# A change to a kernel

A Trainium2 kernel in raw Bass. Each change is traced through the code before it is run; then its result is given, and at the end why.

## The inputs

From the reference program:

~~~python
kernel_name = 'mk_gnn_resnorm_d2_gnn_r16_554ca6'
~~~

The reference program's inputs, by name, type and shape:

~~~text
x: float32 [6250, 256]
src: int32 [100000]
dst: int32 [100000]
edge_type_3: int32 [100000]
node_type_4: int32 [6250]
L0_gnn_W: float32 [256, 256]
L1_gnn_W_Q: float32 [3, 4, 8, 32, 32]
L1_gnn_W_K: float32 [3, 4, 8, 32, 32]
L1_gnn_W_V: float32 [3, 4, 8, 32, 32]
L1_gnn_W_E: float32 [3, 3, 8, 32, 32]
L1_gnn_mu: float32 [3, 8, 3]
L1_gnn_Wo: float32 [3, 256, 256]
L1_gnn_bo: float32 [3, 256]
L1_gnn_ln1_g: float32 [3, 256]
L1_gnn_ln1_b: float32 [3, 256]
L1_gnn_ln2_g: float32 [3, 256]
L1_gnn_ln2_b: float32 [3, 256]
L1_gnn_w1: float32 [3, 256, 1024]
L1_gnn_b1: float32 [3, 1024]
L1_gnn_w2: float32 [3, 1024, 256]
L1_gnn_b2: float32 [3, 256]
L1_gnn_out_g: float32 [256]
L1_gnn_out_b: float32 [256]
~~~

## The kernel

This version passes the check below. Parts that the changes do not touch are left out, as marked.

~~~python
import concourse.bass as bass
from concourse import mybir
from contextlib import ExitStack
F32 = mybir.dt.float32
I32 = mybir.dt.int32
BF16 = mybir.dt.bfloat16
U8 = mybir.dt.uint8
ALU = mybir.AluOpType
ACT = mybir.ActivationFunctionType
AX = mybir.AxisListType
PE_ENGINE = mybir.EngineType.PE
DVE_ENGINE = mybir.EngineType.DVE
ACT_ENGINE = mybir.EngineType.Activation
P = 128
N, E, D = 6250, 100000, 256
LAYERS, HEADS, HD = 3, 8, 32
NODE_TYPES, EDGE_TYPES = 4, 3
HIDDEN = 4 * D
WINDOWS = 50
FILLED = -(-N // P)
NPAD = WINDOWS * P
TYPE_STEP = 8192
NOWHERE = 8191
TILES = 16
# ... lines 25 to 28 left out
RING = 16
TURNS = PAIRS // RING
ROUNDS = BLOCKS // 2
TRIO = [k % 3 for k in range(RING - 1)] + [1]
TRIO_BACK = [next(d for d in range(1, RING) if TRIO[k - d] == TRIO[k]) for k in range(RING)]
assert E // P + WINDOWS <= NT and N <= TYPE_STEP and NPAD < NOWHERE and NT % (2 * TILES) == 0 and TURNS % 2 == 0 and ROUNDS == TURNS
CHUNKS = -(-(NT + 1) // P)
# ... lines 36 to 39 left out
SOFT_EPS = 1e-10
UHEAD = HD + 1
# ... lines 42 to 47 stand in the diff
LOT = 8
LOT_DUOS = LOT // 2
# ... lines 50 to 55 left out
CROSS = 2 * TILES + 1
REC_CARRY = REC_CROSS + 2 * CROSS
REC = REC_CARRY + 1
def need(eng, sem, value):
    if isinstance(value, int) and value <= 0:
        return
    eng.wait_ge(sem, value)
# ... lines 63 to 66 left out
    eng.nop(nofuse=True)
def end_phase(nc, sems):
    engines = (nc.sync, nc.scalar, nc.vector, nc.tensor)
    for k, s in enumerate(sems):
        engines[k % len(engines)].sem_clear(s)
    nc.all_engine_barrier()
IN_RANGE = "windows are clamped to 0..WINDOWS-1 where the words are computed"
def load_words(nc, row, engine, start, tops):
# ... lines 75 to 80 stand in the diff
PE_TOPS = [ROW_TOP] * LOT + [SUM_TOP] * 2 * LOT
RSQRT_SIGNALS = 11
SEED = 0x5F3759DF
def reciprocal_sqrt(v, value, root, bits, half, done, count):
    at = [count]
    def then(inst):
        at[0] += 1
        inst.then_inc(done, 1)
        v.wait_ge(done, at[0])
    then(v.tensor_single_scalar(bits, value.bitcast(I32), 1, ALU.arith_shift_right))
    then(v.tensor_scalar(root.bitcast(I32), bits, -1.0, float(SEED), ALU.mult, ALU.add))
    for _ in range(3):
        then(v.tensor_tensor(half, value, root, ALU.mult))
        then(v.scalar_tensor_tensor(out=half, in0=half, scalar=-0.5, in1=root, op0=ALU.mult, op1=ALU.mult))
        then(v.scalar_tensor_tensor(out=root, in0=half, scalar=1.5, in1=root, op0=ALU.add, op1=ALU.mult))
class Shared:
    pass
def constants(nc, g):
# ... lines 99 to 111 stand in the diff
            def _(sp):
                sp.wait_ge(cleared, 1)
                sp.dma_start(type_rows[0:whole, :],
# ... lines 115 to 125 stand in the diff
                nc.gpsimd.memset(g.tile_hot[:], 1.0).then_inc(made, 1)
                pool.wait_ge(made, 2)
                nc.gpsimd.affine_select(out=g.ident[:], in_=g.ident[:], compare_op=ALU.not_equal, fill=1.0,
                                        base=0, pattern=[[-1, P]], channel_multiplier=1).then_inc(made, 1)
                nc.gpsimd.affine_select(out=g.tile_hot[:], in_=g.tile_hot[:], compare_op=ALU.is_ge, fill=0.0,
                                        base=0, pattern=[[-HEADS, TILES]], channel_multiplier=1).then_inc(made, 1)
                pool.wait_ge(made, 4)
                nc.gpsimd.affine_select(out=g.tile_hot[:], in_=g.tile_hot[:], compare_op=ALU.is_ge, fill=0.0,
                                        base=HEADS - 1, pattern=[[HEADS, TILES]],
                                        channel_multiplier=-1).then_inc(made, 1)
                nc.gpsimd.iota(g.iota[:], [[1, P]], 0, 0, allow_small_or_imprecise_dtypes=True)
                nc.gpsimd.iota(diff[:], [[-1, P]], P, 1).then_inc(made, 1)
            @block.vector
            def _(v):
                v.memset(type_rows[:], 0).then_inc(cleared, 1)
                v.memset(g.zeros_b[:], 0.0)
                v.memset(g.ones[:], 1.0)
                v.memset(g.zeros[:], 0.0)
                v.memset(g.sums[:, (N // P) * D:], 0.0)
                v.wait_ge(made, 6)
                v.tensor_single_scalar(diff[:], diff[:], HEADS - 1, ALU.bitwise_and).then_inc(masks, 1)
                v.wait_ge(masks, 1)
# ... lines 148 to 160 stand in the diff
            return ctx.enter_context(nc.sbuf_tensor(name, shape, dt))
        def sem(name):
            s = ctx.enter_context(nc.semaphore(name))
            sems.append(s)
            return s
        sems = []
        lists = CHUNKS * P
        CHUNK = 5
# ... lines 169 to 180 left out
        probed_rows = sb("ix_probed_rows", [P, P], I32)
        probed_f = sb("ix_probed_f", [P, P])
        probed_low = sb("ix_probed_low", [P, P])
# ... lines 184 to 191 stand in the diff
        base = sb("ix_base", [P, CHUNKS], I32)
        wdiag = sb("ix_wdiag", [P, CHUNKS, P])
# ... lines 194 to 211 left out
        deg_rows = sb("ix_deg_rows", [P, CHUNKS * P])
# ... lines 213 to 218 left out
        cleared, iotas, loaded, loaded_rest, packed, tabled, rowed = (
            sem("ix_cleared"), sem("ix_iotas"), sem("ix_loaded"), sem("ix_loaded_rest"), sem("ix_packed"),
            sem("ix_tabled"), sem("ix_rowed"))
# ... lines 222 to 227 stand in the diff
            g.listed_in, sem("ix_place_ready"), sem("ix_place_turned"), sem("ix_minus_ready"), sem("ix_kv_ready"),
# ... lines 229 to 232 left out
            sem("ix_deg_turned"), sem("ix_deg_rows_ready"), sem("ix_deg_ready"), sem("ix_scales_ready"))
# ... lines 234 to 240 stand in the diff
        tail = E // P - full * P
        rest = E % P
        with nc.Block() as block:
            @block.sync
            def _(sp):
# ... lines 246 to 252 left out
                sp.wait_ge(loaded, 48)
# ... lines 254 to 259 left out
                for w0 in range(0, whole, 2 * CHUNK):
# ... lines 261 to 276 stand in the diff
                nc.gpsimd.iota(limit_row[:], [[P, WINDOWS]], P, 0, allow_small_or_imprecise_dtypes=True)
                nc.gpsimd.iota(limit_col[:], [[0, 1]], P, P, allow_small_or_imprecise_dtypes=True)
                nc.gpsimd.iota(tile_iota[:], [[P, CHUNKS]], 0, 1, allow_small_or_imprecise_dtypes=True).then_inc(iotas, 1)
                pool.wait_ge(rowed, 16)
                pool.wait_ge(probe_ready, 1)
                nc.gpsimd.indirect_dma_start(probed_rows[:], None, g.dst_d, bass.IndirectOffsetOnAxis(probe[:], 0)).then_inc(probed, 16)
                pool.wait_ge(tabled, 48)
                pool.wait_ge(base_ready, 1)
                for c in range(CHUNKS):
                    nc.gpsimd.indirect_dma_start(listed[:, c, :], None, g.pack_d[0:E // P + 1, :],
                                                 bass.IndirectOffsetOnAxis(base_row[:, c:c + 1], 0)).then_inc(listed_in, 16)
            @block.tensor
            def _(t):
                t.wait_ge(low_ready, 1)
                for c in range(CHUNKS):
                    mm = t.matmul(ps[0:WINDOWS, 0, K_COL], low[:, c, :], g.ones[:, 0:1], start=c == 0, stop=c == CHUNKS - 1)
# ... lines 293 to 298 stand in the diff
                mm.then_inc(wrow_spread, 1)
# ... lines 300 to 304 left out
                def histogram(r, b):
                    t.wait_ge(hot_made, r + 1)
                    need(t, degs_copied, r - 1)
                    for u in range(HIST):
                        mm = t.matmul(ps[:, (1, 6)[b], u:u + 1], hot[:, b, :, u], ones_b[:, 0:1], start=True, stop=True)
# ... lines 310 to 317 left out
                for c in range(CHUNKS):
# ... lines 319 to 327 stand in the diff
                for rows, bank in ((src_f, 6), (kv_f, 2)):
                    for c in range(CHUNKS):
                        tr = t.transpose(ps[:, bank + c // 4, (c % 4) * P:(c % 4 + 1) * P], rows[:, c, :], g.ident[:])
                    tr.then_inc(idx_turned, 1)
            @block.scalar
            def _(act):
                for k, (start, stop) in enumerate(((0, 512), (512, lists))):
                    act.wait_ge(place_turned, k + 1)
                    act.activation(minus_place_b[:, start:stop], ps[:, 2 + k, 0:stop - start], ACT.Copy, scale=-1.0).then_inc(minus_ready, 1)
                    act.activation(g.minus_place[:, start:stop], ps[:, 2 + k, 0:stop - start], ACT.Copy, scale=-1.0).then_inc(minus_ready, 1)
                act.wait_ge(deg_turned, 1)
                act.copy(deg_rows[:, 0:512], ps[:, 4, :])
                act.copy(deg_rows[:, 512:lists], ps[:, 5, 0:lists - 512]).then_inc(deg_rows_ready, 1)
                act.wait_ge(x_in, 16 * (-(-whole // (2 * CHUNK)) + 1))
# ... lines 342 to 348 stand in the diff
                    act.copy(idx[:, 0:512], ps[:, bank, :])
                    act.copy(idx[:, 512:NT], ps[:, bank + 1, 0:NT - 512])
            @block.vector
            def _(v):
                steps = [0]
                def then(inst):
                    steps[0] += 1
                    inst.then_inc(vec, 1)
                    v.wait_ge(vec, steps[0])
# ... lines 358 to 369 left out
                shape = [P, CHUNKS, WINDOWS]
# ... lines 371 to 375 left out
                v.scalar_tensor_tensor(out=pack[:], in0=pack[:], scalar=float(P), in1=low_bits[:], op0=ALU.mult, op1=ALU.add).then_inc(packed, 1)
# ... lines 377 to 381 left out
                then(v.tensor_scalar(probed_low[:], probed_f[:], limit_col[:], None, ALU.is_lt))
                then(v.tensor_reduce(count_col[:], probed_low[:], AX.X, ALU.add))
# ... lines 384 to 397 stand in the diff
                then(v.tensor_tensor(mask[:], work[:, TEND, None, :].to_broadcast(shape),
                                     tile_iota[:, :, None].to_broadcast(shape), ALU.is_le))
                PAST, WIN, AT, BASE, WIN_P, BEYOND, WIN_NEXT, LIVE = range(8)
# ... lines 401 to 408 left out
                v.tensor_single_scalar(base_row[:], base[:], 7, ALU.arith_shift_right).then_inc(base_ready, 1)
                for k, shift in enumerate(SHIFTS):
                    v.tensor_single_scalar(shift_bits[:, k], base[:], shift, ALU.bitwise_and)
# ... lines 412 to 423 stand in the diff
                for k, shift in enumerate(SHIFTS):
                    width = P + shift - 1
                    then(v.copy_predicated(listed[:, :, 0:width], shift_bits[:, k, :, None].to_broadcast([P, CHUNKS, width]),
# ... lines 427 to 434 left out
                def hots(r, b):
# ... lines 436 to 454 left out
                then(v.tensor_single_scalar(unpacked[:], unpacked[:], 7, ALU.arith_shift_right))
                v.tensor_single_scalar(type_i[:], unpacked[:], TYPE_STEP.bit_length() - 1, ALU.arith_shift_right)
                then(v.tensor_single_scalar(low_bits[:], unpacked[:], TYPE_STEP - 1, ALU.bitwise_and))
# ... lines 458 to 466 stand in the diff
                v.scalar_tensor_tensor(out=g.dis[:], in0=work[:, DEG], scalar=0.0, in1=work[:, ROOT],
                                       op0=ALU.is_gt, op1=ALU.mult).then_inc(scales_ready, 1)
                v.wait_ge(scales_ready, 1)
# ... lines 470 to 476 stand in the diff
                v.tensor_scalar(key_row[:], key_row[:], -1.0, None, ALU.add).then_inc(key_row_ready, 1)
                v.memset(g.before[:, 0:1], 1.0)
                v.tensor_scalar(g.before[:, 1:BLOCKS], wrow[:, TILES - 1:NT - 1:TILES], -float(P), 1.0, ALU.mult, ALU.add)
# ... lines 480 to 580 left out
        def sb(name, shape, dt=F32):
            return ctx.enter_context(nc.sbuf_tensor(name, shape, dt))
        def sem(name):
            s = ctx.enter_context(nc.semaphore(name))
            sems.append(s)
            return s
        sems = []
        rows = sb("gc_rows", [P, RING * 2 * D])
# ... lines 589 to 593 left out
        staged, placed, hot_ready, summed, evacuated, cleared = (
            sem("gc_staged"), sem("gc_placed"), sem("gc_hot_ready"), sem("gc_summed"), sem("gc_evacuated"),
            sem("gc_cleared"))
# ... lines 597 to 605 left out
        ends_ready, crossed, vec, rec_ready, stored = (
            sem("br_ends"), sem("br_crossed"), sem("br_vec"), sem("br_rec"), sem("br_stored"))
# ... lines 608 to 642 left out
            def _(pool):
                def fetch(k, j, index):
                    nc.gpsimd.indirect_dma_start(
                        rows[:, (2 * k + j) * D:(2 * k + j + 1) * D], None, g.xs_d,
                        bass.IndirectOffsetOnAxis(index, 0)).then_inc(g.landed[k], 16)
                gather_tiles(nc, pool, g.idx_x, stage, staged, (summed,), fetch)
# ... lines 649 to 733 left out
                    def then(inst):
                        signals[0] = signals[0] + 1
                        inst.then_inc(vec, 1)
                        v.wait_ge(vec, signals[0])
# ... lines 738 to 823 left out
STEPS = WINDOWS // 2
# ... lines 825 to 829 left out
def node_steps(eng, emit, peeled=2, after=2):
# ... lines 831 to 839 left out
def two_windows(dram, n):
    return dram[bass.ds(2 * P * n, 2 * P), :].rearrange("(a p) c -> p a c", a=2)
BATCH = 10
BATCHES = -(-FILLED // BATCH)
def batch_of(k):
    return range(BATCH * k, min(BATCH * (k + 1), FILLED))
def step_of(n):
    return range(2 * n, 2 * n + windows_of(n))
def windows_in(dram, some):
    return dram[some[0] * P:(some[-1] + 1) * P, :].rearrange("(w p) c -> p w c", p=P)
# ... lines 850 to 869 left out
def gcn_nodes(nc, g):
    with ExitStack() as ctx:
        def sb(name, shape, dt=F32):
            return ctx.enter_context(nc.sbuf_tensor(name, shape, dt))
        def sem(name):
            s = ctx.enter_context(nc.semaphore(name))
            sems.append(s)
            return s
# ... lines 878 to 881 left out
        at = sb("gn_at", [P, 2, 2, 2, P])
        m = MomentTiles(sb, "gn", BATCH)
        w_in = sem("gn_w_in")
        x_in = [sem(f"gn_x_in{k}") for k in range(BATCHES)]
        scaled, turned, copied, mixed, added, vec, scales_ready, normed, normed_too, stored = (
            sem("gn_scaled"), sem("gn_turned"), sem("gn_copied"), sem("gn_mixed"), sem("gn_added"), sem("gn_vec"),
            sem("gn_scales_ready"), sem("gn_normed"), sem("gn_normed_too"), sem("gn_stored"))
        MIX_BANKS, PER_BATCH, LAG_NORM = 4, BATCH // 2, 7
        SHARED = STEPS - 3
        ps = g.ps
        pj = Projection(nc, g, 0, sb, sem, 6)
        pj.rows = lambda n, b: y[:, bass.ds(n, 1)].rearrange("p a c -> p (a c)")
        with nc.Block() as block:
            @block.sync
            def _(sp):
# ... lines 897 to 903 stand in the diff
                    sp.wait_ge(normed, min(PER_BATCH * (k + 1), SHARED))
                    if k == BATCHES - 1:
                        sp.wait_ge(normed_too, STEPS - SHARED)
                    for dram in (g.x_d, g.x1_d):
                        sp.dma_start(windows_in(dram, some), y[:, some[0]:some[-1] + 1]).then_inc(stored, 16)
                pj.store_all(sp)
                sp.wait_ge(stored, 32 * BATCHES)
            @block.tensor
            def _(t):
# ... lines 913 to 919 left out
                def mix(n):
                    t.wait_ge(copied, n + 1)
                    need(t, added, n - MIX_BANKS + 1)
                    for k in range(windows_of(n)):
                        for c in range(2):
                            mm = t.matmul(ps[:, 2 + n % MIX_BANKS, k * D:(k + 1) * D], at[:, n % 2, k, c, :], w[:, c, :],
# ... lines 926 to 937 left out
                t.wait_ge(added, STEPS)
                pj.multiply_first(t)
                pj.multiply(t)
            @block.scalar
            def _(act):
                def scale(n):
# ... lines 944 to 950 stand in the diff
                    need(act, mixed, n - 1)
                    width = 2 * windows_of(n) * P
                    act.copy(at[:, n % 2].rearrange("p w c n -> p (w c n)")[:, 0:width], ps[:, n % 2, 0:width]).then_inc(copied, 1)
                def normalize(n):
                    batch = n // PER_BATCH
                    act.wait_ge(scales_ready, batch + 1)
                    for win in step_of(n):
                        at_scale = win % BATCH
                        d = act.activation(y[:, win], y[:, win], ACT.Identity, bias=m.shift[:, batch % 2, at_scale:at_scale + 1],
                                           scale=m.rstd[:, batch % 2, at_scale:at_scale + 1])
# ... lines 961 to 984 left out
            def _(pool):
                pj.set_ones(pool)
                pool.wait_ge(normed, 1)
                pj.mask(pool, 0, 0)
                pj.mask(pool, 0, 1)
                with pool.Fori(1, SHARED) as i:
                    pool.wait_ge(normed, i + 1)
                    pj.mask(pool, i, 0)
                    pj.mask(pool, i, 1)
                pool.wait_ge(normed_too, STEPS - SHARED)
                with pool.Fori(SHARED, pj.TURNS - 1) as i:
                    pj.mask(pool, i, 0)
                    pj.mask(pool, i, 1)
                pj.mask(pool, pj.TURNS - 1, 0)
            @block.vector
            def _(v):
# ... lines 1001 to 1006 left out
                def scales(k):
                    statistics(PER_BATCH * (k + 1) - 1).then_inc(vec, 1)
                    signals[0] += 1
                    v.wait_ge(vec, signals[0])
                    need(v, normed, PER_BATCH * (k - 1))
                    norm_scales(v, m, k % 2, slice(0, len(batch_of(k))), vec, signals[0], scales_ready)
                    signals[0] += SCALE_SIGNALS - 1
# ... lines 1014 to 1020 stand in the diff
                        statistics(n - 1)
                    if n % PER_BATCH == PER_BATCH - 1:
                        scales(n // PER_BATCH)
# ... lines 1024 to 1035 left out
class Projection:
# ... lines 1037 to 1040 left out
        def sb(name, shape):
            return stage_sb(name + ("_next" if weight_bank == 3 else ""), shape)
# ... lines 1043 to 1055 left out
        self.stored = [sem(f"pj_stored{b}") for b in range(2)]
        self.ones_set = sem("pj_ones_set")
        self.masked, self.turned, self.copied, self.mixed, self.out_v, self.out_k = (
            sem("pj_masked"), sem("pj_turned"), sem("pj_copied"), sem("pj_mixed"), sem("pj_out_v"), sem("pj_out_k"))
    def bank(self, b, k):
        return self.g.ps[:, 2 + 3 * b + k, 0:len(self.BANK_HEADS[k]) * self.WIDTH].rearrange("p (h o e) -> p h o e", o=PROJ, e=HD)
    def load_weights(self, sp):
# ... lines 1063 to 1066 left out
        sp.dma_start(self.mu[:].rearrange("p h t -> p (h t)"),
                     g.mu[of].rearrange("a h t -> a (h t)").to_broadcast([P, HEADS * EDGE_TYPES])).then_inc(self.k_in, 16)
        for t in range(NODE_TYPES):
            rows = slice(t * HD, (t + 1) * HD)
            for dram, dest in ((g.w_q, self.w[rows, :, 0, :]), (g.w_v, self.w[rows, :, 1, :])):
                sp.dma_start(dest, dram[of, t].rearrange("a h d e -> (a d) h e")).then_inc(self.w_in, 16)
    def store_all(self, sp):
        g = self.g
# ... lines 1075 to 1082 stand in the diff
                             .to_broadcast([P, EDGE_TYPES, UROW])).then_inc(self.stored[b], 16)
        store(0)
# ... lines 1085 to 1087 left out
        for b in range(2):
            sp.wait_ge(self.stored[b], 32 * (self.TURNS - b))
# ... lines 1090 to 1094 left out
    def mix_weights(self, t):
        t.wait_ge(self.kt_copied, 1)
        for h in range(HEADS):
            mm = t.matmul(self.g.ps[:, self.weight_bank + h // 4, (h % 4) * EDGE_TYPES * HD:(h % 4 + 1) * EDGE_TYPES * HD],
# ... lines 1099 to 1107 left out
    def mix(self, t, n, b):
# ... lines 1109 to 1111 left out
        for k, heads in enumerate(self.BANK_HEADS):
            for h in heads:
                mm = t.matmul(self.bank(b, k)[:, h - heads[0]], self.xmt[:, b, h, :], self.w[:, h], start=True, stop=True)
# ... lines 1115 to 1152 left out
        shape = [P, HEADS, NODE_TYPES, HD]
# ... lines 1154 to 1189 left out
SPLIT = 7
HRING = 4
WRING = 4
# ... lines 1193 to 1197 left out
        def sb(name, shape):
            return ctx.enter_context(nc.sbuf_tensor(name + tag, shape, F32))
# ... lines 1200 to 1203 left out
        self.rows = sb("nw_rows", [P, 6, D])
        self.loaded = ctx.enter_context(nc.semaphore("nw_loaded"))
def attention_edges(nc, g, layer, nw):
    with ExitStack() as ctx:
        def sb(name, shape, dt=F32):
            return ctx.enter_context(nc.sbuf_tensor(name + g.tag, shape, dt))
        def sem(name):
            s = ctx.enter_context(nc.semaphore(name))
            sems.append(s)
            return s
# ... lines 1214 to 1241 left out
        (t_cast, h_cast, stepped, multiplied, scored, weighed, weighed_too, evacuated, cleared) = (
            sem("at_t_cast"), sem("at_h_cast"), sem("at_stepped"), sem("at_multiplied"), sem("at_scored"),
            sem("at_weighed"), sem("at_weighed_too"), sem("at_evacuated"), sem("at_cleared"))
# ... lines 1245 to 1248 left out
        ps = g.ps
# ... lines 1250 to 1320 left out
            def _(pool):
                def fetch(k, j, index):
                    nc.gpsimd.indirect_dma_start(
                        kv[:, 2 * k + j, :], None, g.tab_d.rearrange("t n c -> (t n) c"),
                        bass.IndirectOffsetOnAxis(index, 0)).then_inc(g.landed[k], 16)
                gather_tiles(nc, pool, g.idx_kv, stage, staged, (weighed, weighed_too), fetch)
# ... lines 1327 to 1559 left out
def attention_nodes(nc, g, layer, nw, following=None):
    with ExitStack() as ctx:
        def sb(name, shape, dt=F32):
            return ctx.enter_context(nc.sbuf_tensor(name + g.tag, shape, dt))
        def sem(name):
            s = ctx.enter_context(nc.semaphore(name))
            sems.append(s)
            return s
        sems = []
        wo, w1, w2, b1_row, rows, w_in = nw.wo, nw.w1, nw.w2, nw.b1_row, nw.rows, nw.loaded
# ... lines 1570 to 1572 left out
        some = sb("an_some", [P, 2, 2, HEADS])
        part = sb("an_part", [P, 2, 2, HEADS])
        a = sb("an_a", [P, 2, 2, D])
        at = sb("an_at", [P, 2, 2, P])
# ... lines 1577 to 1581 left out
        last = following is None
        scratch = NormTiles(sb, "an", 8 if last else 4)
        JOINT = JOINT_SIGNALS + last
        peeled, after = (4, 3) if last else (2, 2)
# ... lines 1586 to 1591 left out
        x_in = [sem(f"an_x_in{b}") for b in range(2)]
        stored = [sem(f"an_stored{b}") for b in range(2)]
# ... lines 1594 to 1602 left out
        ps = g.ps
        if last:
# ... lines 1605 to 1610 left out
            fin = sb("an_fin", [P, 2, 2, D])
# ... lines 1612 to 1623 left out
        with nc.Block() as block:
            @block.sync
            def _(sp):
                def emit(n, b, i):
# ... lines 1628 to 1634 left out
                    if last and isinstance(n, int) and n == 1:
                        for k, dram in enumerate((g.out_g, g.out_b)):
                            sp.dma_start(fin_rows[:, k, :], dram.rearrange("(a d) -> a d", a=1).to_broadcast([P, D])).then_inc(fin_rows_in, 16)
                    if last and real(n - 2):
                        need(sp, first_biased, n - 3)
                        if windows_of(n - 2) == 2 if isinstance(n, int) else True:
                            sp.dma_start(first[:, b], two_windows(g.x1_d, n - 2)).then_inc(first_in[b], 16)
                        else:
                            sp.dma_start(first[:, b, 0], g.x1_d[2 * P * (n - 2):2 * P * (n - 2) + P, :]).then_inc(first_in[b], 16)
# ... lines 1644 to 1650 stand in the diff
                        pj.load_weights(sp)
                    if pj and isinstance(n, int) and n == STEPS - 1:
                        sp.wait_ge(stored[0], 16)
                        for w in range(2):
                            sp.dma_start(pj_x[:, w, :], g.x_d[w * P:(w + 1) * P, :]).then_inc(pj_x_in[w], 16)
# ... lines 1656 to 1663 stand in the diff
                t.transpose(ps[:, 2, 0:HC], b1_row[:], g.ident[0:HC, 0:HC]).then_inc(b1_turned, 1)
                t.wait_ge(b1_copied, 1)
                def emit(n, b, i):
# ... lines 1667 to 1672 left out
                    if real(n - 2):
                        t.wait_ge(activated, HC * (n - 1) - 2)
                        need(t, vec2, CHAIN2 * (n - 3) + 1)
                        for w in range(windows_of(n - 2) if isinstance(n, int) else 2):
                            for c in range(HC):
                                if w == 0 and c == HC - 2:
                                    t.wait_ge(activated, HC * (n - 1))
                                mm = t.matmul(ps[:, 7, w * D:(w + 1) * D], ht[:, c, w * P:(w + 1) * P], w2[:, c, :],
# ... lines 1681 to 1719 left out
            def _(act):
# ... lines 1721 to 1723 left out
                def second(n):
# ... lines 1725 to 1728 left out
                    for k in range(2):
                        d = act.activation(zn[:, k], y[:, 2 + k], ACT.Identity, bias=scratch.shift[:, 2 + k:3 + k],
                                           scale=scratch.rstd[:, 2 + k:3 + k])
                    d.then_inc(vec2, 1)
                def emit(n, b, i):
                    if last and real(n - 4):
                        act.wait_ge(scaled, JOINT * n)
                        need(act, gained3, n - 5)
                        for k in range(2):
                            d = act.activation(z3[:, b, k], out[:, b, k], ACT.Identity, bias=scratch.shift[:, 4 + k:5 + k],
                                               scale=scratch.rstd[:, 4 + k:5 + k])
# ... lines 1740 to 1746 stand in the diff
                        d.then_inc(final, 1)
                    if real(n):
                        act.wait_ge(a_turned, n + 1)
                        need(act, attended, n)
                        act.copy(at[:].rearrange("p w c n -> p (w c n)"), ps[:, 0, :]).then_inc(a_copied, 1)
# ... lines 1752 to 1912 left out
def gnn_kernel(nc, ins, out):
    g = Shared()
    (g.x, g.src, g.dst, g.edge_type, g.node_type, g.gcn_w, g.w_q, g.w_k, g.w_v, g.w_e, g.mu, g.wo, g.bo, g.ln1_g,
     g.ln1_b, g.ln2_g, g.ln2_b, g.w1, g.b1, g.w2, g.b2, g.out_g, g.out_b) = ins
# ... lines 1917 to 1922 stand in the diff
    g.tab_d = dram("kv_table", (EDGE_TYPES, FILLED * P, SLOT))
    g.hot_d = dram("hot_rows", (BLOCKS, P, DUOS * GROUP), U8)
# ... lines 1925 to 1929 left out
    with ExitStack() as ctx:
        def sb(name, shape, dt=F32):
            return ctx.enter_context(nc.sbuf_tensor(name, shape, dt))
        g.ps = ctx.enter_context(nc.psum_tensor("ps", [P, 8, 512], F32))
        g.ident = sb("ident", [P, P])
        g.minus_ident = sb("minus_ident", [P, P])
        g.iota = sb("iota", [P, P])
        g.ones = sb("ones", [P, P])
        g.zeros = sb("zeros", [P, D])
# ... lines 1939 to 1957 stand in the diff
        g.tag = ""
# ... lines 1959 to 1983 left out
~~~

## The check

Each version is built for the chip and then run in the instruction-level simulator with its race detector on. The run must end, and the outputs must be finite and agree with the reference within bounds. A version can fail by a data race, a semaphore race, a deadlock, NaN or inf, wrong values, a read of memory that it has not written, or a refusal by the build. The simulator fills memory that was never written with NaN and refuses most reads of bytes that still belong to an earlier tile. The race detector takes semaphore waits and drains, with what follows from them, as order. Queue order serves between TensorE's matmuls and transposes, except in the row-tile case below; on another engine it does not order a compute instruction's write after an earlier compute instruction's read, whatever the distance. It also counts as data races, when nothing orders them, two engines on one PSUM bank and 32-partition quadrant, reads included; two matmuls from different row tiles of one tiling mode into one bank and quadrant; and two Pool instructions in which different Q7 cores both read or both write the same 16 partitions, the cores being counted from each operand's start partition. A wait on an engine's compute instruction covers its earlier compute instructions. Most reads of SBUF or PSUM bytes last written under another tensor's name are refused, padding included.

## Change 1, to the kernel above

~~~diff
--- before.py
+++ after.py
@@ -42,6 +42,9 @@
 UROW = HEADS * UHEAD
 SLOT = D + UROW
 ROWS = WINDOWS + 2
+RANKED = N // P
+ORDER_LAST = 60000.0
+assert RANKED == FILLED - 1 == WINDOWS - 2 and (E // P + WINDOWS) * 64 + WINDOWS < ORDER_LAST
 FIRST_ROW, ZERO_ROW, UNREAD_ROW = ROWS, ROWS + 2, ROWS + 3
 SUM_BANK, SUM_BANKS = 4, 4
 MARKS = CHUNKS * P // TILES
@@ -75,6 +78,14 @@
     _, words = nc.values_load_multi_w_load_instructions(
         row[0:1, bass.ds(start, len(tops))], [engine], skip_runtime_bounds_check_because=IN_RANGE)
     return [nc.s_assert_within(w, 0, top, skip_runtime_bounds_check_because=IN_RANGE) for w, top in zip(words, tops)]
+def whole_window_row(nc, g, eng, at):
+    _, (row,) = nc.values_load_multi_w_load_instructions(
+        g.window_rows[0:1, bass.ds(at, 1)], [eng.engine], skip_runtime_bounds_check_because=IN_RANGE)
+    return nc.s_assert_within(row, 0, (RANKED - 1) * P, skip_runtime_bounds_check_because=IN_RANGE)
+def window_row(nc, g, eng, at):
+    _, (row,) = nc.values_load_multi_w_load_instructions(
+        g.window_rows[0:1, bass.ds(at, 1)], [eng.engine], skip_runtime_bounds_check_because=IN_RANGE)
+    return nc.s_assert_within(row, 0, RANKED * P, skip_runtime_bounds_check_because=IN_RANGE)
 SUM_TOP = (SUM_BANK + SUM_BANKS - 1) * 512
 ROW_TOP = UNREAD_ROW * UROW
 EVAC_TOPS = [SUM_TOP] * LOT + [ROW_TOP] * LOT
@@ -99,13 +110,10 @@
     with ExitStack() as ctx:
         diff = ctx.enter_context(nc.sbuf_tensor("diff", [P, P], I32))
         type_rows = ctx.enter_context(nc.sbuf_tensor("type_rows", [WINDOWS, P], I32))
-        type_rows_f = ctx.enter_context(nc.sbuf_tensor("type_rows_f", [WINDOWS, P], F32))
-        type_col = ctx.enter_context(nc.sbuf_tensor("type_col", [P, WINDOWS], F32))
         made = ctx.enter_context(nc.semaphore("const_made"))
         masks = ctx.enter_context(nc.semaphore("const_masks"))
         cleared = ctx.enter_context(nc.semaphore("const_cleared"))
         loaded = ctx.enter_context(nc.semaphore("const_loaded"))
-        turned = ctx.enter_context(nc.semaphore("const_turned"))
         whole = N // P
         with nc.Block() as block:
             @block.sync
@@ -115,11 +123,6 @@
                              g.node_type[0:whole * P].rearrange("(w p) -> w p", p=P)).then_inc(loaded, 16)
                 sp.dma_start(type_rows[whole:whole + 1, 0:N - whole * P],
                              g.node_type[whole * P:N].rearrange("(w p) -> w p", w=1)).then_inc(loaded, 16)
-            @block.tensor
-            def _(t):
-                t.wait_ge(made, 6)
-                t.wait_ge(masks, 3)
-                t.transpose(g.ps[:, 0, 0:WINDOWS], type_rows_f[:], g.ident[0:WINDOWS, 0:WINDOWS]).then_inc(turned, 1)
             @block.gpsimd
             def _(pool):
                 nc.gpsimd.memset(g.ident[:], 0.0).then_inc(made, 1)
@@ -148,13 +151,8 @@
                 v.tensor_single_scalar(g.same_head[:], diff[:], 0, ALU.is_equal).then_inc(masks, 1)
                 v.tensor_scalar(g.minus_ident[:], g.ident[:], -1.0, None, ALU.mult)
                 v.wait_ge(loaded, 32)
-                v.tensor_copy(type_rows_f[:], type_rows[:]).then_inc(masks, 1)
-                v.wait_ge(turned, 1)
-                v.tensor_copy(type_col[:], g.ps[:, 0, 0:WINDOWS]).then_inc(masks, 1)
-                v.wait_ge(masks, 4)
-                for k in range(NODE_TYPES):
-                    v.tensor_scalar(g.type_hot[:, :, k], type_col[:], float(k), None, ALU.is_equal)
-        end_phase(nc, [made, masks, cleared, loaded, turned])
+                v.tensor_copy(g.type_rows_f[:], type_rows[:])
+        end_phase(nc, [made, masks, cleared, loaded])
 def index_tiles(nc, g):
     with ExitStack() as ctx:
         def sb(name, shape, dt=F32):
@@ -184,8 +182,16 @@
         count_col = sb("ix_count_col", [P, 1])
         end_col = sb("ix_end_col", [P, 1])
         end_diag = sb("ix_end_diag", [P, WINDOWS])
-        work = sb("ix_work", [P, 12, WINDOWS])
-        ints = sb("ix_ints", [P, WINDOWS], I32)
+        work = sb("ix_work", [P, 16, WINDOWS])
+        ints = sb("ix_ints", [P, 2, WINDOWS], I32)
+        diagonal = sb("ix_diagonal", [P, 5, WINDOWS])
+        cols = sb("ix_cols", [P, 5])
+        smaller = sb("ix_smaller", [P, WINDOWS])
+        rank_col = sb("ix_rank_col", [P, 1])
+        ranked = sb("ix_ranked", [P, WINDOWS])
+        by_rank = sb("ix_by_rank", [P, 4, WINDOWS])
+        type_col = sb("ix_type_col", [P, WINDOWS])
+        real_window_hot = sb("ix_real_window_hot", [P, CHUNKS, WINDOWS])
         mask = sb("ix_mask", [P, CHUNKS, WINDOWS])
         window_hot = sb("ix_window_hot", [P, CHUNKS, WINDOWS])
         tv = sb("ix_tile_values", [P, 8, CHUNKS])
@@ -222,6 +228,7 @@
         low_ready, low_counted, probe_ready, probed, end_ready, end_spread = (
             sem("ix_low_ready"), sem("ix_low_counted"), sem("ix_probe_ready"), g.probed, sem("ix_end_ready"),
             sem("ix_end_spread"))
+        ranks_ready, ranks_spread = sem("ix_ranks_ready"), sem("ix_ranks_spread")
         vec, base_ready, wdiag_ready, wrow_spread, wrow_copied = (
             sem("ix_vec"), sem("ix_base_ready"), sem("ix_wdiag_ready"), sem("ix_wrow_spread"), sem("ix_wrow_copied"))
         listed_in, place_ready, place_turned, minus_ready, kv_ready, idx_turned = (
@@ -234,7 +241,8 @@
         x_in, scaled, scaled_too, key_row_ready, stored = (
             sem("ix_x_in"), sem("ix_scaled"), sem("ix_scaled_too"), sem("ix_key_row_ready"), sem("ix_stored"))
         ps = g.ps
-        K_COL, END_AT, DEG_AT = slice(0, 1), slice(64, 64 + WINDOWS), slice(128, 128 + WINDOWS)
+        K_COL, END_AT, DEG_AT = slice(0, 1), slice(64, 64 + WINDOWS), slice(128, 128 + 2 * WINDOWS)
+        RANKS_AT, TYPES_AT = slice(232, 232 + 4 * WINDOWS), slice(440, 440 + WINDOWS)
         x_rows = g.sums[:, 0:WINDOWS * D].rearrange("p (w c) -> p w c", c=D)
         whole = N // P
         full = E // P // P
@@ -261,16 +269,17 @@
                     w1 = min(w0 + 2 * CHUNK, whole)
                     sp.dma_start(x_rows[:, w0:w1, :], g.x[w0 * P:w1 * P, :].rearrange("(w p) c -> p w c", p=P)).then_inc(x_in, 16)
                 sp.dma_start(x_rows[0:N - whole * P, whole, :], g.x[whole * P:N, :]).then_inc(x_in, 16)
-                sp.dma_start(g.x_d[0:N, :], g.x).then_inc(stored, 16)
-                sp.dma_start(g.x_d[N:N + P, :], g.zeros[:, 0:D]).then_inc(stored, 16)
-                sp.dma_start(g.x_d[N + P:NPAD, :], g.zeros[0:NPAD - N - P, 0:D]).then_inc(stored, 16)
+                sp.dma_start(g.x_pad[0:N, :], g.x).then_inc(stored, 16)
+                sp.dma_start(g.x_pad[N:N + P, :], g.zeros[:, 0:D]).then_inc(stored, 16)
+                sp.dma_start(g.x_pad[N + P:NPAD, :], g.zeros[0:NPAD - N - P, 0:D]).then_inc(stored, 16)
+                sp.dma_start(g.x_d[FILLED * P:NPAD, :], g.zeros[:, 0:D]).then_inc(stored, 16)
                 for k in range(WINDOWS // CHUNK):
                     sp.wait_ge((scaled, scaled_too)[k % 2], k // 2 + 1)
                     sp.dma_start(g.xs_d[k * CHUNK * P:(k + 1) * CHUNK * P, :].rearrange("(w p) c -> p w c", p=P),
                                  x_rows[:, k * CHUNK:(k + 1) * CHUNK, :]).then_inc(stored, 16)
                 sp.wait_ge(key_row_ready, 1)
                 sp.dma_start(g.key_d.rearrange("(c p) e -> p c e", p=P), key_row[:]).then_inc(stored, 16)
-                sp.wait_ge(stored, 16 * (4 + WINDOWS // CHUNK))
+                sp.wait_ge(stored, 16 * (5 + WINDOWS // CHUNK))
             @block.gpsimd
             def _(pool):
                 nc.gpsimd.iota(raw[:, 1, full, :], [[1, P]], 0, 0).then_inc(cleared, 1)
@@ -293,6 +302,9 @@
                 mm.then_inc(low_counted, 1)
                 t.wait_ge(end_ready, 1)
                 t.matmul(ps[:, 0, END_AT], g.ones[:], end_diag[:], start=True, stop=True).then_inc(end_spread, 1)
+                t.wait_ge(ranks_ready, 1)
+                t.matmul(ps[:, 0, RANKS_AT], g.ones[:], by_rank[:].rearrange("p a w -> p (a w)"), start=True, stop=True)
+                t.matmul(ps[:, 0, TYPES_AT], g.type_rows_f[:], ranked[0:WINDOWS, :], start=True, stop=True).then_inc(ranks_spread, 1)
                 t.wait_ge(wdiag_ready, 1)
                 for c in range(CHUNKS):
                     mm = t.matmul(ps[:, 4 + c // 4, (c % 4) * P:(c % 4 + 1) * P], g.ones[:], wdiag[:, c, :], start=True, stop=True)
@@ -319,9 +331,10 @@
                     tr = t.transpose(ps[:, 4 + c // 4, (c % 4) * P:(c % 4 + 1) * P], deg_cols[:, c * P:(c + 1) * P], g.ident[:])
                 tr.then_inc(deg_turned, 1)
                 t.wait_ge(deg_rows_ready, 1)
-                for c in range(CHUNKS):
-                    mm = t.matmul(ps[:, 0, DEG_AT], deg_rows[:, c * P:(c + 1) * P], window_hot[:, c, :],
-                                  start=c == 0, stop=c == CHUNKS - 1)
+                for k, hots in enumerate((window_hot, real_window_hot)):
+                    for c in range(CHUNKS):
+                        mm = t.matmul(ps[:, 0, 128 + k * WINDOWS:128 + (k + 1) * WINDOWS], deg_rows[:, c * P:(c + 1) * P], hots[:, c, :],
+                                      start=c == 0, stop=c == CHUNKS - 1)
                 mm.then_inc(deg_ready, 1)
                 t.wait_ge(kv_ready, 1)
                 t.wait_ge(minus_ready, 4)
@@ -342,7 +355,7 @@
                 act.wait_ge(scales_ready, 1)
                 for k in range(1, WINDOWS // CHUNK, 2):
                     for w in range(k * CHUNK, (k + 1) * CHUNK):
-                        d = act.activation(x_rows[:, w, :], x_rows[:, w, :], ACT.Copy, scale=g.dis[:, w:w + 1])
+                        d = act.activation(x_rows[:, w, :], x_rows[:, w, :], ACT.Copy, scale=g.dis[:, 1, w:w + 1])
                     d.then_inc(scaled_too, 1)
                 for k, (idx, bank) in enumerate(((g.idx_x, 6), (g.idx_kv, 2))):
                     act.wait_ge(idx_turned, k + 1)
@@ -384,14 +397,31 @@
                 then(v.scalar_tensor_tensor(out=end_col[:], in0=first[:], scalar=float(P), in1=count_col[:], op0=ALU.mult, op1=ALU.add))
                 v.tensor_scalar(end_diag[:], g.ident[:, 0:WINDOWS], end_col[:], None, ALU.mult).then_inc(end_ready, 1)
                 v.wait_ge(end_spread, 1)
-                END, START, COUNT, TILED, TEND, TST, OFF = range(7)
+                END, START, COUNT, TILED, ORDER, TEND, TST, OFF = range(8)
+                WINDOW = COUNT
                 v.memset(work[:, START, 0:1], 0.0)
+                v.memset(work[:, ORDER, RANKED:RANKED + 1], ORDER_LAST)
+                v.memset(work[:, ORDER, RANKED + 1:WINDOWS], ORDER_LAST + 1.0)
                 then(v.tensor_copy(work[:, END], ps[:, 0, END_AT]))
                 then(v.tensor_copy(work[:, START, 1:WINDOWS], work[:, END, 0:WINDOWS - 1]))
                 then(v.tensor_tensor(work[:, COUNT], work[:, END], work[:, START], ALU.subtract))
-                then(v.tensor_scalar(ints[:], work[:, COUNT], float(P - 1), None, ALU.add))
-                then(v.tensor_single_scalar(ints[:], ints[:], 7, ALU.arith_shift_right))
-                then(v.tensor_scalar(work[:, TILED], ints[:], 1.0, None, ALU.max))
+                then(v.tensor_scalar(ints[:, 0], work[:, COUNT], float(P - 1), None, ALU.add))
+                then(v.tensor_single_scalar(ints[:, 0], ints[:, 0], 7, ALU.arith_shift_right))
+                then(v.tensor_scalar(work[:, TILED], ints[:, 0], 1.0, None, ALU.max))
+                v.tensor_copy(work[:, WINDOW], g.iota[:, 0:WINDOWS])
+                then(v.scalar_tensor_tensor(out=work[:, ORDER, 0:RANKED], in0=work[:, TILED, 0:RANKED], scalar=64.0,
+                                            in1=g.iota[:, 0:RANKED], op0=ALU.mult, op1=ALU.add))
+                then(v.tensor_tensor(diagonal[:], work[:, 0:5], g.ident[:, None, 0:WINDOWS].to_broadcast([P, 5, WINDOWS]), ALU.mult))
+                then(v.tensor_reduce(cols[:], diagonal[:], AX.X, ALU.add))
+                then(v.tensor_scalar(smaller[:], work[:, ORDER], cols[:, ORDER:ORDER + 1], None, ALU.is_lt))
+                then(v.tensor_reduce(rank_col[:], smaller[:], AX.X, ALU.add))
+                then(v.tensor_scalar(ranked[:], g.iota[:, 0:WINDOWS], rank_col[:], None, ALU.is_equal))
+                v.tensor_tensor(by_rank[:], ranked[:, None, :].to_broadcast([P, 4, WINDOWS]),
+                                cols[:, 0:4, None].to_broadcast([P, 4, WINDOWS]), ALU.mult).then_inc(ranks_ready, 1)
+                v.wait_ge(ranks_spread, 1)
+                v.tensor_copy(type_col[:], ps[:, 0, TYPES_AT])
+                then(v.tensor_copy(work[:, 0:4].rearrange("p a w -> p (a w)"), ps[:, 0, RANKS_AT]))
+                v.tensor_scalar(g.window_rows[:], work[0:1, WINDOW], float(P), None, ALU.mult)
                 then(v.tensor_tensor_scan(work[:, TEND], work[:, TILED], g.zeros[:, 0:WINDOWS], 0.0, ALU.add, ALU.add))
                 then(v.tensor_tensor(work[:, TST], work[:, TEND], work[:, TILED], ALU.subtract))
                 v.scalar_tensor_tensor(out=work[:, OFF], in0=work[:, TST], scalar=-float(P), in1=work[:, START], op0=ALU.mult, op1=ALU.add)
@@ -412,12 +442,18 @@
                 then(v.tensor_tensor(mask[:], window_hot[:], work[:, END, None, :].to_broadcast(shape), ALU.mult))
                 then(v.tensor_reduce(tv[:, PAST], mask[:], AX.X, ALU.add))
                 then(v.tensor_tensor(tv[:, LIVE], tv[:, PAST], base[:], ALU.subtract))
+                then(v.tensor_tensor(mask[:], window_hot[:], work[:, WINDOW, None, :].to_broadcast(shape), ALU.mult))
+                then(v.tensor_reduce(tv[:, PAST], mask[:], AX.X, ALU.add))
+                v.tensor_tensor(real_window_hot[:], g.iota[:, None, 0:WINDOWS].to_broadcast(shape),
+                                tv[:, PAST, :, None].to_broadcast(shape), ALU.is_equal)
                 v.tensor_scalar(tv[:, WIN_P], tv[:, WIN], float(P), None, ALU.mult)
                 then(v.tensor_scalar(tv[:, BEYOND], tile_iota[:], float(NT), None, ALU.is_ge))
                 then(v.tensor_tensor(tv[:, WIN_NEXT], tv[:, WIN], tv[:, BEYOND], ALU.add))
                 for c in range(CHUNKS):
                     d = v.tensor_scalar(wdiag[:, c, :], g.ident[:], tv[:, WIN_NEXT, c:c + 1], None, ALU.mult)
                 d.then_inc(wdiag_ready, 1)
+                for k in range(NODE_TYPES):
+                    v.tensor_scalar(g.type_hot[:, :, k], type_col[:], float(k), None, ALU.is_equal)
                 for c in range(CHUNKS):
                     v.tensor_scalar(spare[:, c, :], g.iota[:], tv[:, LIVE, c:c + 1], float(4 * P), ALU.is_ge, ALU.mult)
                 v.wait_ge(listed_in, 16 * CHUNKS)
@@ -458,9 +494,9 @@
                 then(v.tensor_copy(src_f[:], low_bits[:]))
                 v.scalar_tensor_tensor(out=kv_f[:], in0=type_i[:], scalar=float(FILLED * P), in1=src_f[:], op0=ALU.mult,
                                        op1=ALU.add).then_inc(kv_ready, 1)
-                DEG, SAFE, ROOT, HALF = 7, 8, 9, 10
+                DEG, SAFE, ROOT, HALF = (slice(8 + 2 * k, 10 + 2 * k) for k in range(4))
                 v.wait_ge(deg_ready, 1)
-                then(v.tensor_copy(work[:, DEG], ps[:, 0, DEG_AT]))
+                then(v.tensor_copy(work[:, DEG].rearrange("p a w -> p (a w)"), ps[:, 0, DEG_AT]))
                 then(v.tensor_scalar(work[:, SAFE], work[:, DEG], 1.0, None, ALU.max))
                 reciprocal_sqrt(v, work[:, SAFE], work[:, ROOT], ints[:], work[:, HALF], vec, steps[0])
                 steps[0] += RSQRT_SIGNALS
@@ -470,7 +506,7 @@
                 v.wait_ge(x_in, 16 * (-(-whole // (2 * CHUNK)) + 1))
                 for k in range(0, WINDOWS // CHUNK, 2):
                     rows = x_rows[:, k * CHUNK:(k + 1) * CHUNK, :]
-                    v.tensor_tensor(rows, rows, g.dis[:, k * CHUNK:(k + 1) * CHUNK, None].to_broadcast([P, CHUNK, D]),
+                    v.tensor_tensor(rows, rows, g.dis[:, 1, k * CHUNK:(k + 1) * CHUNK, None].to_broadcast([P, CHUNK, D]),
                                     ALU.mult).then_inc(scaled, 1)
                 then(v.tensor_tensor(spare[:], place[:], tv[:, WIN_P, :, None].to_broadcast([P, CHUNKS, P]), ALU.add))
                 then(v.scalar_tensor_tensor(out=key_row[:], in0=spare[:], scalar=1.0, in1=valid[:], op0=ALU.add, op1=ALU.mult))
@@ -897,7 +933,8 @@
                 sp.dma_start(w[:], g.gcn_w.rearrange("(c k) n -> k c n", c=2)).then_inc(w_in, 16)
                 for k in range(BATCHES):
                     some = batch_of(k)
-                    sp.dma_start(y[:, some[0]:some[-1] + 1], windows_in(g.x_d, some)).then_inc(x_in[k], 16)
+                    for at in some:
+                        sp.dma_start(y[:, at, :], g.x_pad[bass.ds(window_row(nc, g, sp, at), P), :]).then_inc(x_in[k], 16)
                 pj.load_weights(sp)
                 for k in range(BATCHES):
                     some = batch_of(k)
@@ -944,7 +981,7 @@
                     need(act, turned, n - 1)
                     for k, win in enumerate(step_of(n)):
                         d = act.activation(a[:, n % 2, k], g.sums[:, UROW * (win + 1):UROW * (win + 1) + D], ACT.Copy,
-                                           scale=g.dis[:, win:win + 1])
+                                           scale=g.dis[:, 0, win:win + 1])
                     d.then_inc(scaled, 1)
                 def copy(n):
                     act.wait_ge(turned, n + 1)
@@ -1014,7 +1051,7 @@
                 for n in range(STEPS):
                     width = windows_of(n)
                     v.wait_ge(mixed, n + 1)
-                    v.wait_ge(x_in[n // PER_BATCH], 16)
+                    v.wait_ge(x_in[n // PER_BATCH], 16 * len(batch_of(n // PER_BATCH)))
                     v.tensor_tensor(y[:, 2 * n:2 * n + width], ps[:, 2 + n % MIX_BANKS, 0:width * D].rearrange("p (w c) -> p w c", c=D),
                                     y[:, 2 * n:2 * n + width], ALU.add).then_inc(added, 1)
                     if n % PER_BATCH:
@@ -1075,8 +1112,9 @@
         def store(i, both=True):
             for b in range(2 if both else 1):
                 n = 2 * i + b
+                row = window_row(self.nc, g, sp, n)
                 sp.wait_ge(self.out_k, n + 1)
-                rows = g.tab_d[:, bass.ds(P * n, P), :].rearrange("t p c -> p t c")
+                rows = g.tab_d[:, bass.ds(row, P), :].rearrange("t p c -> p t c")
                 sp.dma_start(rows[:, :, 0:D], self.ks[:, b].rearrange("p t h e -> p t (h e)")).then_inc(self.stored[b], 16)
                 sp.dma_start(rows[:, :, D:SLOT],
                              self.vs[:, b].rearrange("p h e -> p (h e)")[:, None, :]
@@ -1644,7 +1682,9 @@
                     if last and real(n - 5):
                         sp.wait_ge(final, n - 4)
                         if windows_of(n - 5) == 2 if isinstance(n, int) else True:
-                            sp.dma_start(two_windows(g.out, n - 5), fin[:, 1 - b]).then_inc(stored[1 - b], 16)
+                            for w in range(2):
+                                row = whole_window_row(nc, g, sp, 2 * (n - 5) + w)
+                                sp.dma_start(g.out[bass.ds(row, P), :], fin[:, 1 - b, w, :]).then_inc(stored[1 - b], 16)
                         else:
                             sp.dma_start(g.out[N - left:N, :], fin[0:left, 1 - b, 0, :]).then_inc(stored[1 - b], 16)
                     if pj and isinstance(n, int) and n == 1:
@@ -1656,8 +1696,9 @@
                 node_steps(sp, emit, peeled, after)
                 if pj:
                     pj.store_all(sp)
-                sp.wait_ge(stored[0], 16 * ((STEPS + 1) // 2))
-                sp.wait_ge(stored[1], 16 * (STEPS // 2))
+                each = 32 if last else 16
+                sp.wait_ge(stored[0], each * (STEPS // 2) + 16)
+                sp.wait_ge(stored[1], each * (STEPS // 2))
             @block.tensor
             def _(t):
                 t.wait_ge(w_in, 16 * 10)
@@ -1740,7 +1781,7 @@
                         d.then_inc(third, 1)
                     if last and real(n - 5):
                         act.wait_ge(scaled, JOINT * n)
-                        need(act, stored[1 - b], 16 * (i - 3 + b))
+                        need(act, stored[1 - b], 32 * (i - 3 + b))
                         for k in range(2):
                             d = act.activation(fin[:, 1 - b, k], y4[:, 1 - b, k], ACT.Identity, bias=scratch.shift[:, 6 + k:7 + k],
                                                scale=scratch.rstd[:, 6 + k:7 + k])
@@ -1917,6 +1958,7 @@
     g.out = out
     def dram(name, shape, dt=F32):
         return nc.dram_tensor(name, shape, dt, kind="Internal").ap()
+    g.x_pad = dram("x_padded", (NPAD, D))
     g.x_d = dram("x_state", (NPAD, D))
     g.x1_d = dram("x_first", (NPAD, D))
     g.xs_d = dram("x_scaled", (NPAD, D))
@@ -1939,19 +1981,21 @@
         g.same_head = sb("same_head", [P, P])
         g.tile_hot = sb("tile_hot", [P, TILES])
         g.type_hot = sb("type_hot", [P, WINDOWS, NODE_TYPES])
-        g.dis = sb("dis", [P, WINDOWS])
+        g.dis = sb("dis", [P, 2, WINDOWS])
+        g.window_rows = sb("window_rows", [1, WINDOWS], I32)
         g.zeros_b = sb("zeros_b", [P, UROW], BF16)
         g.tab = sb("words", [P, LOTS * WORDS], I32)
         g.idx_kv = sb("idx_kv", [P, NT], I32)
         g.sums = sb("sums", [P, (ROWS + 4) * UROW])
         g.landed = [ctx.enter_context(nc.semaphore(f"landed{k}")) for k in range(RING)]
         g.probed, g.listed_in = (ctx.enter_context(nc.semaphore(name)) for name in ("probed", "listed_in"))
-        constants(nc, g)
         with nc.sbuf_tensor("before", [P, BLOCKS], F32) as g.before, \
+                nc.sbuf_tensor("type_rows_f", [WINDOWS, P], F32) as g.type_rows_f, \
                 nc.sbuf_tensor("minus_iota", [P, P], F32) as g.minus_iota, \
                 nc.sbuf_tensor("minus_place", [P, CHUNKS * P], F32) as g.minus_place, \
                 nc.sbuf_tensor("gcn_words", [P, GCN_LOTS * GCN_WORDS], I32) as g.gcn_tab, \
                 nc.sbuf_tensor("idx_x", [P, NT], I32) as g.idx_x:
+            constants(nc, g)
             index_tiles(nc, g)
             gcn_edges(nc, g)
         gcn_nodes(nc, g)
~~~

### Trace

1. The hunks, in order:
 - Constants `RANKED = 48`, `ORDER_LAST = 60000.0`, and an assert.
 - `whole_window_row` and `window_row` load a register from `g.window_rows`.
 - `constants` drops `type_col`, `turned` and the PE transpose. It writes `g.type_rows_f` in the end.
 - `index_tiles` SBUF: `work` 12 to 16 rows, `ints` two rows, plus `diagonal`, `cols`, `smaller`, `rank_col`, `ranked`, `by_rank`, `type_col`, `real_window_hot`.
 - Semaphores `ranks_ready`, `ranks_spread`. PSUM bank 0 columns `DEG_AT`, `RANKS_AT`, `TYPES_AT`.
 - SP stores `x_pad` and the tail of `x_d`; the `stored` total changes.
 - PE: two rank matmuls and a second degree group. ACT and DVE: `g.dis[:, 1]`.
 - DVE: ranking, reload of `work[:, 0:4]`, `real_window_hot`, `type_hot`, degree rows by slices.
 - `gcn_nodes`: 49 row loads into `y`, `g.dis[:, 0]`, new `x_in` count.
 - `Projection.store_all`: table row from `window_row`.
 - `attention_nodes`: two output DMAs per step, new `stored` counts.
 - `gnn_kernel`: `x_pad`, `dis`, `window_rows`, `type_rows_f`; `constants` moves inside the `with`.

2. Assert: N // P = 48, FILLED - 1 = 48, WINDOWS - 2 = 48. (781 + 50) * 64 + 50 = 53234 < 60000. It holds.

3. `constants`: do the removed increments leave a wait behind? `masks` now reaches 2, and the only remaining wait on it is `v.wait_ge(masks, 1)`. The waits for 3 and 4 and the wait on `turned` went with their blocks. `type_rows_f` is written after `v.wait_ge(loaded, 32)`; `type_rows` was cleared before the loads, so row 49 and the tail of row 48 are zeros. Its readers are in the next phase, past the block's end and the `all_engine_barrier()` in `end_phase`. `g.zeros` and `g.minus_ident`, which carry no increment, cross the same boundary. The name `g.type_rows_f` is still allocated while `index_tiles` runs.

4. PSUM bank 0 columns: K 0..1, END 64..114, DEG 128..228, RANKS 232..432, TYPES 440..490. They are disjoint and below 512. The second degree group writes 178..228, as `128 + k * WINDOWS` gives. Does its `start` harm the first group? The Trainium skill's PSUM page says that the start flag clears bits over the bank, not data. The first group has finished by then, so its sums stay. The rank matmuls come between complete groups as well.

5. Bank 0 collisions: DVE copies `ps[:, 0, END_AT]` under `then`, then raises `ranks_ready`, for which PE waits. DVE reads TYPES and RANKS only after `ranks_spread`, attached to the second matmul; that wait covers the first. The next printed PE write into bank 0 is the degree group, after `t.wait_ge(wdiag_ready, 1)`, which DVE raises after both copies. The types matmul contracts 50 partitions and the one before it 128, so the two are in different tiling modes and both start at row 0; they are not two row tiles of one mode.

6. Ranking values. END is spread over all partitions by the ones matmul, so `work[:, 0:5]` is the same everywhere. ORDER has entries 0..47 from TILED * 64 + window, entry 48 = 60000, entry 49 = 60001; every element of the five rows is written before `diagonal`. On partition w < 50 `cols` holds that window's values. The orders differ because window < 64, so the ranks are a permutation with 48 and 49 fixed. Partitions 50..127: `ident[p, 0:50]` is zero, so `cols` is 0, nothing is smaller, rank is 0, and `ranked[p, 0]` = 1. Does this spoil rank 0? `by_rank` multiplies by `cols` = 0, and the types matmul takes `ranked[0:WINDOWS]` only. It does not.

7. DVE ordering in this stretch. `WINDOW = COUNT` is overwritten by the iota copy; the last read of COUNT is the `ints[:, 0]` line under `then`. The memsets of ORDER and the iota copy have no increment of their own, but the later `then` waits cover them. `ranked` and `cols` are waited for before `by_rank`. `work[:, 0:4]` is rewritten after the `diagonal` read was waited for. `window_rows` reads `work[0:1, WINDOW]` after a `then`; shapes are [1, 50] on both sides. `type_col` is covered by the next `then`.

8. Tile tables. TEND, TST, OFF now use rank order; START and END are reloaded in the same order, so each tile's base points at its real edges. Lines 401 to 408 are left out; a use of COUNT there would see window numbers, but nothing printed shows one. `tv[:, PAST]` is read into LIVE under `then` before it is rewritten, and `mask` likewise after its reduction. A tile without a hot window would get real window 0. Only tiles with no live edges could be so, and such a tile adds zero degree. `real_window_hot` is finished before `wdiag_ready`, which PE has waited for.

9. Degrees: DEG = 8..10, SAFE = 10..12, ROOT = 12..14, HALF = 14..16, with OFF at 7. `work` has 16 rows. `ints[:]` is [P, 2, 50], as are the slices, so `reciprocal_sqrt` has equal shapes. `g.dis[:, 0]` is by rank and scales `g.sums`; `g.dis[:, 1]` is by real window and scales `x_rows`, whose rows are loaded in real order. The gather table `xs_d` stays real, as do the source indices.

10. `stored` in `index_tiles`: four padding and copy DMAs, 10 chunks and one key store are 15, and 5 + 10 = 15. `x_pad` rows 0..6249, 6250..6377, 6378..6399 are all written. `x_d` rows 6272..6399 are zeroed, and the 49 windows below come from the stores in `gcn_nodes`. Nothing printed reads those rows of `x_d` before them.

11. `gcn_nodes`: batches hold 10, 10, 10, 10, 9 windows, so `x_in[k]` ends at 160 or 144, and DVE waits for `16 * len(batch)`. That is the full total, so partial completions cannot satisfy it. The row for rank 48 is 6144, within `RANKED * P`, and 6144 + 128 = 6272 ≤ 6400. `y` is by rank, like the sums, `x1_d`, `x_d` and `type_hot`.

12. `store_all`: rank n's K and V go to the real row in `tab_d`, while `kv_f` indexes real sources. Ranks 0..48 cover all 49 windows once; the top row 6144 + 128 equals FILLED * P. `self.nc` is set, if at all, in the omitted constructor; the printed lines do not settle it.

13. Output: step n' = n - 5 puts 32 on `stored[n' % 2]`, the last (24) puts 16. Even: 12 * 32 + 16 = 400, as waited; odd: 12 * 32 = 384. For the other layers 16 * 12 + 16 = 208 = 16 * 13, as before. ACT before reuse: n = 7 (i = 3, b = 1) waits 32 on `stored[0]`, the one earlier store pair of n' = 0. n = 8 (i = 4, b = 0) waits 32 on `stored[1]`, from n' = 1. n = 29 (i = 14, b = 1) waits 384, twelve pairs. Each is the sum of everything issued so far, so no increment of a later DMA can stand in. Rows: ranks 0..47 give at most 6016; the last partial window stays at rank 48, matching `g.out[N - left:N]`.

14. Space: new per-partition bytes in `index_tiles` are 800 + 200 + 1000 + 20 + 200 + 4 + 200 + 800 + 200 + 1400, about 4.8 KB, plus 512 + 200 + 200 outside. Many allocations are left out, so the total cannot be formed. Register use by the unrolled loads on SP cannot be seen either.

15. Weighing: the printed counts, orders and index spaces close. The riskiest new access is the SP register read of `g.window_rows`, written by DVE without an increment; `index_tiles` follows it with `then` waits and ends before `gcn_nodes` starts. The remaining risk lies in space, registers and omitted uses of the reordered rows. The forecast is a pass.

Verdict before the run: it passes the check (chance of passing: 80 in 100).

### Result

The version passed the check. It also gave the right result on a Trainium2 chip.

## Why change 1 passed

A near version produced NaN or inf:

~~~text
NonfiniteError: x_state has 32768 nan elements, 50%
~~~

From that version to this one:

~~~diff
--- before.py
+++ after.py
@@ -273,4 +273,5 @@
                 sp.dma_start(g.x_pad[N:N + P, :], g.zeros[:, 0:D]).then_inc(stored, 16)
                 sp.dma_start(g.x_pad[N + P:NPAD, :], g.zeros[0:NPAD - N - P, 0:D]).then_inc(stored, 16)
+                sp.dma_start(g.x_d[FILLED * P:NPAD, :], g.zeros[:, 0:D]).then_inc(stored, 16)
                 for k in range(WINDOWS // CHUNK):
                     sp.wait_ge((scaled, scaled_too)[k % 2], k // 2 + 1)
@@ -279,5 +280,5 @@
                 sp.wait_ge(key_row_ready, 1)
                 sp.dma_start(g.key_d.rearrange("(c p) e -> p c e", p=P), key_row[:]).then_inc(stored, 16)
-                sp.wait_ge(stored, 16 * (4 + WINDOWS // CHUNK))
+                sp.wait_ge(stored, 16 * (5 + WINDOWS // CHUNK))
             @block.gpsimd
             def _(pool):
~~~

The place most easily broken is the tail of `g.x_d`. Before the change, the copy of `g.x` and two zero stores filled all 6400 rows of it. The change sends those three stores to `g.x_pad`. After that, `gcn_nodes` writes `g.x_d` only through `windows_in(dram, some)`, for 49 windows, which are rows 0 to 6271.

The line `sp.dma_start(g.x_d[FILLED * P:NPAD, :], g.zeros[:, 0:D]).then_inc(stored, 16)` fills the other 128 rows, 6272 to 6399. The final wait rises to 16 * 15 to cover it: 4 stores, 10 chunks and 1 key store.

The near version lacks that store, and its message counts 32768 NaN elements, which is 128 * 256, in `x_state`, the name of `g.x_d`. The 50% means an access of 65536 elements, or 256 rows. That is likely a two-window read at step 24, rows 6144 to 6399; the reading line is left out.

The rule comes from the check: memory never written is NaN in the simulator, and NaN on the way fails a version. Rank order does not disturb this, since `g.x_d` is held by rank and rank 49 is always the unfilled window. What the near version would do on a chip is not run.

The trace in hindsight. The forecast was right. Step 10 decided it: it found rows 6272 to 6399 of `x_d` zeroed and the wait at 15 increments. It took the store as present and did not say why it is needed; its words "Nothing printed reads those rows" speak of the 49 windows before their stores, not of the tail, whose reading line is left out. Step 15 then named `g.window_rows` as the riskiest access instead.



Step 8 rested on left-out uses of COUNT and on a guess about tiles with no live edges. Step 12 rested on the omitted constructor for `self.nc`, and step 14 on unseen space and registers. The passing run settles these for the build and the simulator; the correct result on the chip agrees.

To carry over. When a change redirects the stores that filled a DRAM buffer to a new one, list every row of the old buffer and find who still writes it before a read, including padding rows that a fixed two-window read may fetch.
